# A change to a kernel

A Trainium2 kernel in raw Bass. Each change is traced through the code before it is run; then its result is given, and at the end why.

## The inputs

From the reference program:

~~~python
kernel_name = 'mk_vit_tower_d1_tok_img512_r4_1c4fde'
~~~

The reference program's inputs, by name, type and shape:

~~~text
x: float32 [8, 512, 64, 2]
L0_tok_w1: float32 [64, 8]
L0_tok_w2: float32 [64, 8]
L0_tok_w3: float32 [64, 64]
L0_tok_w4: float32 [64, 8]
L0_tok_w5: float32 [64, 8]
L0_tok_w6: float32 [64, 64]
L0_tok_w7: float32 [64, 8]
L0_tok_w8: float32 [64, 8]
L0_tok_w9: float32 [64, 64]
L0_tok_w10: float32 [64, 8]
L0_tok_w11: float32 [64, 8]
L0_tok_w12: float32 [64, 64]
L0_tok_alpha: float32 [1]
L0_tok_gamma: float32 [1]
L0_attn_norm_g: float32 [128]
L0_attn_norm_b: float32 [128]
L0_attn_W_in: float32 [256, 128]
L0_attn_W_res: float32 [256, 256]
L0_attn_A: float32 [256]
L0_attn_W_B: float32 [256, 128]
L0_attn_w_delta: float32 [128]
L0_attn_b_delta: float32 []
L0_attn_ro_g: float32 [256]
L0_attn_ro_b: float32 [256]
L0_attn_W_ro: float32 [128, 256]
L0_attn_b_ro: float32 [128]
L0_attn_W_gate: float32 [128, 128]
L0_attn_b_gate: float32 [128]
L0_ffn_Wa: float32 [3, 160, 160]
L0_ffn_ba: float32 [3, 160]
L0_ffn_Ws: float32 [3, 160, 160]
L0_ffn_bs: float32 [3, 160]
~~~

## The kernel

This version passes the check below. Parts that the changes do not touch are left out, as marked.

~~~python
from contextlib import ExitStack
import numpy as np
import concourse.bass as bass
from concourse import mybir
F32 = mybir.dt.float32
F16 = mybir.dt.float16
BF16 = mybir.dt.bfloat16
I32 = mybir.dt.int32
ALU = mybir.AluOpType
ACT = mybir.ActivationFunctionType
AX_X = mybir.AxisListType.X
B, L, C = 8, 512, 64
D = C // 8
P = 128
NA = 4
NQ = L // P
NT = NQ * B
H = 256
NH = H // P
# ... lines 20 to 22 left out
AHEAD = 9
# ... lines 24 to 30 left out
COLS_AT = GATE_AT + P + 1
# ... lines 32 to 40 left out
def build(nc, x, w_wall, w_mats, w_rows, out):
    ctx = ExitStack()
    with ctx:
        def sb(name, shape, dt=F32):
            return ctx.enter_context(nc.sbuf_tensor(name, shape, dt))
        def sem(name):
            return ctx.enter_context(nc.semaphore(name))
        ident = sb("ident", [P, P])
        ident16 = sb("ident16", [P, P], F16)
        ballast = sb("ballast", [P, 512], F16)
        ones = sb("ones", [P, P])
        wall = sb("wall", [P, 2 * P + NA * C])
        mats = sb("mats", [P, MATS])
        res_raw = mats[:, 0:NH * H]
        in_raw = mats[:, 512:768]
        b_raw = mats[:, 768:1024]
        ro_raw = mats[:, 1024:1280].rearrange("p (m k) -> p m k", m=NH)
        gate_t = mats[:, GATE_AT:GATE_AT + P + 1]
        a_cols, ro_g_cols, ro_b_cols = (mats[:, COLS_AT + n * NH:COLS_AT + n * NH + NH] for n in range(3))
        cols = mats[:, COLS_AT + 3 * NH:COLS_AT + 3 * NH + 3]
        rows = sb("rows", [P, ROWS])
        a_row, b_ro_row, b_gate_row = rows[:, 0:H], rows[:, H:H + P], rows[:, H + P:H + 2 * P]
        b_delta_col, alpha_col, gamma_col = (rows[:, H + 2 * P + n:H + 2 * P + n + 1] for n in range(3))
        ro_tmp = sb("ro_tmp", [P, H])
# ... lines 65 to 70 stand in the diff
        b_t = sb("b_t", [P, H])
        ro_pair = sb("ro_pair", [P, NH, 2 * P])
        ro_row = sb("ro_row", [P, P])
        ro_s = sb("ro_s", [P, NH, P])
        ys = sb("ys", [P, NH * B, 1 + L])
        early = ys[:, :, :].rearrange("p n t -> p (n t)")
        x_t = early[:, 0:B * L].rearrange("p (b l) -> p b l", b=B)
        wall_sq = early[:, B * L:B * L + 512]
        rounded = early[:, B * L + 512:B * L + 1024].bitcast(F16).rearrange("p (i l) -> p i l", i=2)
        res_abs = early[:, B * L + 1024:B * L + 1536]
# ... lines 81 to 107 left out
        coef = sb("coef", [P, NA])
# ... lines 109 to 127 left out
        carry_id = sb("carry_id", [P, P], F16)
# ... lines 129 to 139 left out
        ssm = keep[:, 0:SSM_LEN].rearrange("p (m q n) -> p m q n", m=NH, q=NQ + 1)
        ssm_b_bar = keep[:, SSM_LEN:SSM_LEN + 2 * P].rearrange("p (s n) -> p s n", s=2)
        r_pre = k32[:, 0:4 * P].rearrange("p (e r n) -> p e r n", e=2, r=2)
        r_act = k32[:, 512:512 + 4 * P].rearrange("p (e r n) -> p e r n", e=2, r=2)
        r_diff = k32[:, 1024:1024 + P]
        r_base = k32[:, 1152:1152 + P]
        PS = ctx.enter_context(nc.psum_tensor("PS", [P, 8, 512], F32))
        PRE = [PS[:, i, :].rearrange("p (r m t b) -> p r m t b", r=REGIONS, m=NH, b=B) for i in range(2)]
        X = [PS[:, 2 + a, :] for a in range(NA)]
# ... lines 149 to 159 stand in the diff
        bounds_ready = sem("bounds_ready")
        mix_ready = sem("mix_ready")
        ro_scaled = sem("ro_scaled")
        ro_summed = sem("ro_summed")
        hi_made = sem("hi_made")
        wt_ready = sem("wt_ready")
        cvec_ready = sem("cvec_ready")
        z_bias_ready = sem("z_bias_ready")
        walls_squared = sem("walls_squared")
        walls_summed = sem("walls_summed")
        squared = sem("squared")
        energy_summed = sem("energy_summed")
        sc_step = sem("sc_step")
        sc_root = sem("sc_root")
        scaled = sem("scaled")
        projected = sem("projected")
        rounded_ready = sem("rounded_ready")
        stacked = sem("stacked")
        scored = sem("scored")
        top_ready = sem("top_ready")
# ... lines 180 to 202 left out
        gate_raw = sem("gate_raw")
# ... lines 204 to 257 left out
        def alone(j):
            return j < AHEAD - 1
        def half_q(c):
            return c // 2
        FIRST_DECAY = NT - AHEAD + 1
# ... lines 263 to 270 left out
        def rest_of_readouts(readout):
            for n in range(IN_SCAN, NT + LAGS - 1):
                for u in range(4):
                    readout(u, n, n % 2, range(max(0, n - NT + 1), LAGS), NT * NH, BODIES, alone=True)
# ... lines 275 to 282 left out
        def _(sp):
# ... lines 284 to 287 left out
            for j in range(0, NT):
                sp.wait_ge(r_out, j + 1)
                sp.dma_start(out_v[:, bass.ds(tile_q(j), 1), bass.ds(j % B, 1), :], gate_all[:, bass.ds(j, 1), :]
# ... lines 291 to 293 left out
        def _(pool):
# ... lines 295 to 302 left out
            g.memset(ident[:, :], 0.0).then_inc(zeros_ready, 1)
            g.memset(ones[:, :], 1.0)
            g.memset(minus_half[:, :], -0.5)
            g.memset(eps_col[:, :], EPS)
            g.memset(shift_rows[:, :], 0.0)
            pool.wait_ge(zeros_ready, 1)
            g.affine_select(out=ident[:, :], in_=ident[:, :], compare_op=ALU.not_equal, fill=1.0, base=0,
                            pattern=[[-1, P]], channel_multiplier=1).then_inc(const_ready, 1)
            pool.wait_ge(const_ready, 1)
            g.tensor_copy(ident16[:, :], ident[:, :]).then_inc(const_ready, 1)
            g.memset(half_col[:, :], 0.5)
# ... lines 314 to 320 stand in the diff
            def root(first, last, n):
                pool.wait_ge(sc_step, n)
                g.tensor_tensor(s_two[:, first:last], s_col[:, first:last], minus_half[:, :].to_broadcast([P, last - first]), ALU.pow
                                ).then_inc(sc_root, 1)
            def work(p, j):
                a = of_a(p, 12 if alone(j) else 9, 2)
                if a is not None:
                    pool.wait_ge(prob_ready, j * NA + a + 1)
                    if j > 0:
                        pool.wait_ge(pv_done, (j - 1) * NA + a + 1)
                    g.tensor_tensor(prob_lo[:, a, :], prob[:, a, :], prob_hi[:, a, :], ALU.subtract).then_inc(prob_lo_ready, 1)
                if p == 21:
                    pool.wait_ge(coef_ready, j + 1)
                    g.tensor_tensor(o_mul[:, :, :], o_sb[:, :, 0:C], coef[:, :].rearrange("p (a o) -> p a o", o=1).to_broadcast([P, NA, C]),
# ... lines 335 to 337 left out
                    g.tensor_tensor(h_all[:, j, :].rearrange("p (g c) -> p g c", c=C), o4[:, :, 0, :], o4[:, :, 1, :], ALU.add
                                    ).then_inc(h_ready, 1)
                if p == 23:
# ... lines 341 to 345 left out
                    var = mean_var[:, s, 1:2]
                    pool.wait_ge(stat_ready, j + 1)
                    if j > 1:
                        pool.wait_ge(gate_raw, j - 1)
                    step(g.tensor_scalar(small[:, s, 0:1], var, 1.0 + EPS, EPS * EPS, ALU.mult, ALU.add), 1)
                    g.tensor_tensor(small[:, s, 1:2], small[:, s, 0:1], minus_half[:, :], ALU.pow).then_inc(norm_ready, 1)
                    step(g.tensor_tensor(small[:, s, 2:3], var, eps_col[:, :], ALU.add), 2)
                    step(g.tensor_tensor(small[:, s, 3:4], small[:, s, 2:3], minus_half[:, :], ALU.pow), 3)
                    pool.wait_ge(norm_ready, j + 1)
# ... lines 355 to 371 stand in the diff
                    tiles_at(work, p, i + AHEAD)
            def readout(u, n, e, active, fed, kept_bodies, alone=False):
                if 4 in active and u == (3 if alone else 0):
                    j = n - 4
                    pool.wait_ge(readout_normed, j + 1 + TWO_FREE)
                    pool.sem_inc(pool_waited, 1)
                    res = gate_all[:, bass.ds(j, 1), :].rearrange("p o n -> p (o n)")
                    g.tensor_tensor(res, res, h_all[:, bass.ds(j, 1), :].rearrange("p o n -> p (o n)"), ALU.add
                                    ).then_inc(r_out, 1)
                if 2 in active and u == 1 and not alone:
                    j = n - 2
                    now = h_all[:, bass.ds(j, 1), :].rearrange("p o n -> p (o n)")
                    pool.wait_ge(r_gelu, j + 1 + TWO_FREE)
                    pool.wait_ge(h2_ready, j + TWO_FREE)
                    g.tensor_tensor(r_diff, r_act[:, e, 0, :], r_act[:, e, 1, :], ALU.subtract).then_inc(r_diff_ready, 1)
                    g.tensor_tensor(r_base, r_act[:, e, 1, :], now, ALU.add).then_inc(r_base_ready, 1)
                if 3 in active and u == (3 if alone else 2):
# ... lines 389 to 393 left out
                    g.tensor_tensor(ln_small[:, s, 0:1], ln_mv[:, s, 1:2], eps_col[:, :], ALU.add).then_inc(ln_var_ready, 1)
# ... lines 395 to 400 left out
                if 1 in active and u == 2:
                    j = n - 1
                    pool.wait_ge(r_stats, j + 1)
                    g.tensor_tensor(r_var[:, :], r_mv[:, :, 1:2].rearrange("p r o -> p (r o)"), r_eps[:, :], ALU.add
# ... lines 405 to 409 left out
                if 2 in active and u == 2 and not alone:
# ... lines 411 to 414 left out
                    g.tensor_tensor(r_diff, r_diff, gate_all[:, bass.ds(j, 1), :].rearrange("p o n -> p (o n)"), ALU.mult
                                    ).then_inc(r_blend, 1)
                    now = h_all[:, bass.ds(j, 1), :].rearrange("p o n -> p (o n)")
# ... lines 418 to 420 left out
                    g.tensor_tensor(now, r_base, r_diff, ALU.add).then_inc(h2_ready, 1)
# ... lines 422 to 430 left out
        def _(act):
            a_ = nc.scalar
            act.dma_start(mats[:, :], w_mats).then_inc(mats_loaded, 16)
            act.dma_start(rows[:, :], w_rows.to_broadcast([P, ROWS])).then_inc(rows_loaded, 16)
            act.preload_act_table(ACT.Exp)
            def square(b):
                act.wait_ge(x_loaded[b], 16)
                a_.activation(h_all[:, b * NQ:b * NQ + NQ, :].rearrange("p n c -> p (n c)"), x_t[:, b, :], ACT.Square, accum_out=energy[:, b:b + 1]).then_inc(squared, 1)
            def evacuate(b, k):
                n = b * 4 + k
                act.wait_ge(projected, n + 1)
                act.wait_ge(scaled, 1 if b < 2 else 2)
                if k < 2:
                    if b > 0:
                        act.wait_ge(stacked, n - 3)
                    a_.activation(rounded[:, k, :], PS[:, n % 2, :], ACT.Identity, scale=sign_s[:, k, b:b + 1],
                                  bias=k_bias[:, :] if k else 0.0).then_inc(rounded_ready, 1)
                else:
                    if n == 2:
                        act.wait_ge(const_ready, 3)
                    v1 = values[:, b * NQ + 2 * (k - 2):b * NQ + 2 * (k - 2) + 2, :, 0:C].rearrange("p n a c -> p (n a) c")
                    a_.activation(v1, PS[:, n % 2, :].rearrange("p (a c) -> p a c", c=C), ACT.Identity, scale=s_col[:, b:b + 1]
                                  ).then_inc(rounded_ready, 1)
            def work(p, j):
                first = 10 if alone(j) else 8
                a = of_a(p, first, 2)
                if a is not None:
# ... lines 458 to 460 left out
                    a_.activation(prob[:, a, :], X[a], ACT.Exp, scale=e_col[:, j % B:j % B + 1])
                a = of_a(p, first + 1, 2)
                if a is not None:
                    if j > 0:
                        act.wait_ge(pv_done, (j - 1) * NA + a + 1)
                    a_.activation(prob_hi[:, a, :], X[a], ACT.Exp, scale=e_col[:, j % B:j % B + 1]).then_inc(prob_ready, 1)
                if p == (21 if alone(j) else 19):
# ... lines 468 to 470 left out
                    a_.copy(o_sb[:, :, :], OUT).then_inc(o_ready, 1)
                if p == (30 if alone(j) or j == NT - 1 else 32):
                    act.wait_ge(gate_raw, j + 1)
                    a_.activation(gate_all[:, j, :], gate_pre[:, :], ACT.Tanh, scale=0.5).then_inc(gate_ready, 1)
            def scan(t, i, r):
                act.wait_ge(pre_ready, i * STEPS + (t + 1))
                pre = PRE[t % 2][:, r, :, t // 2, :]
                a_.activation(y16[:, :].rearrange("p (m b) -> p m b", m=NH), pre, ACT.Tanh, scale=back).then_inc(y16_ready, 1)
                a_.activation(ys[:, :, bass.ds(i * STEPS + (1 + t), 1)].rearrange("p (m b) o -> p m (b o)", m=NH), pre,
# ... lines 480 to 491 stand in the diff
                square(b)
            for j in range(AHEAD):
                for p in range(STEPS):
# ... lines 495 to 501 stand in the diff
            act.reg_load(keep_scale, setup[0:1, 24:25].bitcast(I32))
            for i in range(FIRST_DECAY):
                for t in range(STEPS):
                    scan(t, i, i % REGIONS)
                    tiles_at(work, t, i + AHEAD)
            def decay(n):
                c, m = n // 2, n % 2
                act.wait_ge(spread, 4 * c + 4)
                a_.activation(ssm[:, m, 1 + c // 2, (c % 2) * 4 * P:(c % 2) * 4 * P + 4 * P], PS[:, 4 + c % 2, :], ACT.Exp,
                              scale=a_cols[:, m:m + 1]).then_inc(decayed, 1)
            def readout(u, n, e, active, fed, kept_bodies, alone=False):
                def norm(j, s):
                    act.wait_ge(ln_dev_ready, j + 1 + TWO_FREE)
                    a_.activation(gate_all[:, bass.ds(j, 1), :].rearrange("p o n -> p (o n)"),
                                  h_all[:, bass.ds(j, 1), :].rearrange("p o n -> p (o n)"), ACT.Identity,
# ... lines 517 to 521 left out
                if 2 in active and u == 0 and not alone:
                    gelu(n - 2)
                if 2 in active and u == 1 and alone:
                    gelu(n - 2)
                if 3 in active and u == 3 and not alone:
                    norm(n - 3, 1 - e)
                if 4 in active and u == 2 and alone and n > IN_SCAN:
                    norm(n - 4, e)
                if 1 in active and u == 2:
                    gate = gate_all[:, bass.ds(n - 1, 1), :].rearrange("p o n -> p (o n)")
# ... lines 532 to 550 left out
                for t in range(STEPS):
                    scan(t, i, i % REGIONS)
                    body_readouts(readout, t, i)
            rest_of_readouts(readout)
        @block.vector
        def _(dve):
            v = nc.vector
            n = [0]
            def seq(i):
                n[0] += 1
# ... lines 561 to 566 stand in the diff
                    v.reduce_sum(picked[:, k, :], at[:, :, row:row + size], AX_X)
                seq(v.tensor_scalar(picks[:, 0, 0, 0:1], ident[:, 0:1], 1.0, None, ALU.mult))
                seq(v.reduce_sum(pat[:, :], picked[:, :, :], AX_X))
                v.tensor_scalar(sign[:, :], pat[:, 0:2], 2.0, -1.0, ALU.mult, ALU.add)
                seq(v.tensor_scalar(k_bias[:, :], pat[:, 2:3], SHIFT_UP, None, ALU.mult))
# ... lines 572 to 577 stand in the diff
                size = last - first
                at = slice(first, last)
                dve.wait_ge(energy_summed, group + 1)
                v.tensor_scalar(s_col[:, at], MISC[:, first:last], col_max[:, :], 4.0, ALU.mult, ALU.max).then_inc(sc_step, 1)
                dve.wait_ge(sc_root, group + 1)
                seq(v.tensor_scalar(s_col[:, at].bitcast(I32), s_two[:, at].bitcast(I32), 0x7F800000, None, ALU.bitwise_and))
                seq(v.tensor_scalar(s_col[:, at], s_col[:, at], QKV_UP, None, ALU.mult))
                v.reciprocal(inv_s[:, at], s_col[:, at])
                for k in range(2):
                    v.tensor_scalar(sign_s[:, k, at], s_col[:, at], sign[:, k:k + 1], None, ALU.mult)
                    v.tensor_scalar(pick_s[:, k, at], s_col[:, at], pat[:, k:k + 1], None, ALU.mult)
                seq(v.tensor_tensor(s_two[:, at], s_col[:, at], s_col[:, at], ALU.mult))
                v.tensor_scalar(shift_col[:, at], s_two[:, at], SHIFT / SHIFT_UP, None, ALU.mult)
                v.scalar_tensor_tensor(e_col[:, at], inv_s[:, at], float(D) ** -0.5, inv_s[:, at], ALU.mult, ALU.mult
                                       ).then_inc(scaled, 1)
            def stack(b, k):
                n_ = b * 4 + k
                dve.wait_ge(rounded_ready, n_ + 1)
                if k < 2:
                    out_, exact = (q_stack, k_stack)[k][:, b, :], pick_s[:, k, b:b + 1]
                    v.scalar_tensor_tensor(out_, PS[:, n_ % 2, :], exact, rounded[:, k, :], ALU.mult, ALU.subtract).then_inc(stacked, 1)
                else:
# ... lines 600 to 611 stand in the diff
                seq(v.tensor_scalar(setup[:, 20:22], cols[:, 0:2], -1.0, None, ALU.mult))
# ... lines 613 to 625 stand in the diff
                v.memset(mix[:, 1:2], 1.0)
                seq(v.memset(mix[:, 3:4], 1.0))
                v.memset(y16[:, :], 0.0).then_inc(y16_ready, 1)
# ... lines 629 to 643 stand in the diff
                seq(v.scalar_tensor_tensor(setup[:, 4:5], setup[:, 22:23], 2.0 ** -12, setup[:, 19:20], ALU.mult, ALU.max))
                for one in (setup[:, 4:5], setup[:, 22:23]):
                    seq(v.tensor_scalar(one.bitcast(I32), one.bitcast(I32), 0x7F800000, None, ALU.bitwise_and))
                v.reciprocal(setup[:, 5:6], setup[:, 4:5])
                seq(v.reciprocal(setup[:, 23:24], setup[:, 22:23]))
                v.tensor_scalar(setup[:, 6:7], setup[:, 5:6], WEIGHT_UP * LEAK, None, ALU.mult)
                v.tensor_scalar(setup[:, 7:8], setup[:, 4:5], 1.0 / WEIGHT_UP, None, ALU.mult)
# ... lines 651 to 674 stand in the diff
                if a is not None:
                    dve.wait_ge(scored, j * NA + a + 1)
                    v.reduce_max(top[:, a:a + 1], X[a], AX_X).then_inc(top_ready, 1)
                if p == (8 if alone(j) else 4):
                    if j > 0:
                        dve.wait_ge(shift_turned, j)
                    dve.wait_ge(top_ready, j * NA + NA)
                    rows4 = shift_rows[:, :].rearrange("p (a r) -> p a r", a=NA)
                    hi = rows4[:, :, 0:1].rearrange("p a o -> p (a o)")
                    v.tensor_scalar(hi, top[:, :], 1.0 / SHIFT_UP, shift_col[:, b:b + 1], ALU.mult, ALU.subtract)
                    v.tensor_scalar(shift_raw[:, :], top[:, :], 1.0 / SHIFT_UP, shift_col[:, b:b + 1], ALU.mult, ALU.subtract
                                    ).then_inc(shift_made, 1)
                    dve.wait_ge(shift_made, j + 1)
                    v.tensor_tensor(rows4[:, :, 1:2].rearrange("p a o -> p (a o)"), shift_raw[:, :], hi, ALU.subtract
                                    ).then_inc(shift_ready, 1)
                if p == (8 if alone(j) else 6):
                    dve.wait_ge(shift_turned, j + 1)
                    v.tensor_tensor(q_tile[:, :], TURNED16, q_stack[:, b, q * P:q * P + P], ALU.add).then_inc(q_ready, 1)
                if p == 21:
# ... lines 694 to 698 left out
                    v.reciprocal(coef[:, :], o_sb[:, :, C:C + 1].rearrange("p a o -> p (a o)")).then_inc(inv_ready, 1)
                    dve.wait_ge(inv_ready, j + 1)
                    v.tensor_tensor(coef[:, :], coef[:, :], mix_s[:, b, :], ALU.mult).then_inc(coef_ready, 1)
# ... lines 702 to 706 left out
                if p == 25:
# ... lines 708 to 710 left out
                    v.tensor_scalar(x_hat[:, :], h_all[:, j, :], mean_var[:, s, 0:1], small[:, s, 1:2], ALU.subtract, ALU.mult
                                    ).then_inc(hat_ready, 1)
                if p == 26:
# ... lines 714 to 716 left out
                    v.tensor_copy(x_hat_t[:, :], MISC[:, 0:P]).then_inc(hat_copied, 1)
                if p == 27:
                    dst = xn[:, B:].rearrange("p (q t b) -> p q t b", q=NQ, b=B)
                    v.tensor_scalar(dst[:, q, :, b], MISC[:, 0:P], cols[:, 0:1], cols[:, 1:2], ALU.mult, ALU.add).then_inc(xn_ready, 1)
                if p == 28:
# ... lines 722 to 724 left out
                    v.scalar_tensor_tensor(dst[:, q % 2, :, b], last, -KEEP, now, ALU.mult, ALU.add).then_inc(xd_ready, 1)
                if p == 29:
# ... lines 727 to 730 left out
                    v.tensor_copy(z_all[:, j:j + 1], MISC[:, P:P + 1])
                    v.scalar_tensor_tensor(gate_pre[:, :], MISC[:, 0:P], small[:, s, 5:6], b_gate_row, ALU.mult, ALU.add
                                           ).then_inc(gate_raw, 1)
            def scan(t, i, r):
                n = i * STEPS + (t + 1)
                dve.wait_ge(acted, n)
                v.tensor_tensor(y_lo[:, :], ys[:, :, bass.ds(i * STEPS + (1 + t), 1)].rearrange("p n o -> p (n o)"), y16[:, :],
                                ALU.subtract).then_inc(lo_ready, 1)
                dve.wait_ge(kp_ready, n + 1)
                v.scalar_tensor_tensor(kp_lo[:, :].rearrange("p (m b) -> p m b", m=NH), PRE[t % 2][:, r, :, t // 2, :], setup[:, 24:25],
                                       kp16[:, :].rearrange("p (m b) -> p m b", m=NH), ALU.mult, ALU.subtract
                                       ).then_inc(kp_lo_ready, 1)
            def sigma_row(m, j, at, size, done):
                col = tile_q(j) * P + at
                row = ys[:, bass.ds(m * B + j % B, 1), bass.ds(col + 1, size)].rearrange("p o n -> p (o n)")
                v.tensor_tensor_scan(row, keep_row[:, 0:size], row, ys[:, bass.ds(m * B + j % B, 1), bass.ds(col, 1)]
                                     .rearrange("p o n -> p (o n)"), ALU.mult, ALU.add).then_inc(done, 1)
            def sigma(t, i):
                at = (1, 5) if i >= FIRST_DECAY else (8, 15)
                if i >= B and t in at:
                    dve.wait_ge(sigma_ready, (i - B - B) * NH + NH + ROWS_FREE)
                    sigma_row(at.index(t), i - B, 0, P, sigma_ready)
                if i >= BODIES - NQ and t in (3, 7, 11, 15):
                    n = (i - (BODIES - NQ)) * 4 + t // 4
# ... lines 755 to 772 stand in the diff
            for i in range(FIRST_DECAY):
                for t in range(STEPS):
                    scan(t, i, i % REGIONS)
                    sigma(t, i)
                    tiles_at(work, t, i + AHEAD)
            def ssm_row(s, c):
                at = bass.ds((c % 2) * 4 * P + (s % 4) * P, P)
                return ssm[:, s // 4, bass.ds(half_q(c) + 1, 1), at].rearrange("p o n -> p (o n)")
            def feed(s, c):
# ... lines 782 to 786 left out
                v.scalar_tensor_tensor(ssm_b_bar[:, s % 2, :], ssm_row(s, c), 1.0, PS[:, 6 + s % 2, 0:P],
                                       ALU.subtract, ALU.mult).then_inc(ssm_scaled, 1)
            def recur(s, c):
# ... lines 790 to 794 left out
                v.tensor_tensor_scan(row, row, ssm_b_bar[:, s % 2, :],
                                     ssm[:, m, bass.ds(half_q(c), 1), bass.ds((c % 2) * 4 * P + k * P + P - 1, 1)
                                         ].rearrange("p o n -> p (o n)"), ALU.mult, ALU.add).then_inc(ssm_done, 1)
            def blend(j, e):
                now = h_all[:, bass.ds(j, 1), :].rearrange("p o n -> p (o n)")
                dve.wait_ge(r_gelu, j + 1 + TWO_FREE)
                dve.wait_ge(h2_ready, j + TWO_FREE)
                v.tensor_tensor(r_diff, r_act[:, e, 0, :], r_act[:, e, 1, :], ALU.subtract).then_inc(r_diff_ready, 1)
                v.tensor_tensor(r_base, r_act[:, e, 1, :], now, ALU.add).then_inc(r_base_ready, 1)
                dve.wait_ge(r_diff_ready, j + 1)
                dve.wait_ge(gate_scaled, j + 1)
                v.tensor_tensor(r_diff, r_diff, gate_all[:, bass.ds(j, 1), :].rearrange("p o n -> p (o n)"), ALU.mult
# ... lines 807 to 809 left out
                v.tensor_tensor(now, r_base, r_diff, ALU.add).then_inc(h2_ready, 1)
            def readout(u, n, e, active, fed, kept_bodies, alone=False):
                if 0 in active and alone and n >= NT - B and u < NH:
# ... lines 813 to 815 left out
                if 2 in active and u == 2 and alone:
                    blend(n - 2, e)
                if 3 in active and u == (2 if alone else 0):
# ... lines 819 to 821 left out
                    v.bn_stats(ln_st[:, :], h_all[:, bass.ds(n - 3, 1), :].rearrange("p o n -> p (o n)")).then_inc(ln_stat_a, 1)
                if 3 in active and u == (2 if alone else 1):
# ... lines 824 to 827 left out
                if 1 in active and u == (0 if alone else 1):
                    for r in range(2):
                        dve.wait_ge(read_piece, (n - 1) * 4 + (2 * r + 2) + EIGHT_FREE)
                        v.bn_stats(r_st[:, r, :], PS[:, read_banks(n - 1, 1 - e) + r, 0:H]).then_inc(r_stat_a, 1)
                if 1 in active and u == (1 if alone else 2):
# ... lines 833 to 839 left out
                if 1 in active and u == 3:
# ... lines 841 to 843 left out
                    for r in range(2):
                        last = v.scalar_tensor_tensor(r_pre[:, 1 - e, r, :], PS[:, read_banks(n - 1, 1 - e) + r, H:H + P],
                                                      r_dev[:, 1 - e, r:r + 1], ro_row[:, :], ALU.mult, ALU.add)
                    last.then_inc(readout_scaled, 1)
            dve.wait_ge(gate_raw, NT)
            seq(v.tensor_scalar(z_all[:, :], z_all[:, :], setup[:, 12:13], None, ALU.add))
# ... lines 850 to 855 left out
            v.tensor_tensor(delta[:, :], delta[:, :], sp_tmp[:, 0, :], ALU.add).then_inc(sp_step, 1)
# ... lines 857 to 884 left out
        def _(pe):
            t_ = nc.tensor
            def project(b, k):
                n = b * 4 + k
                bank = PS[:, n % 2, :]
# ... lines 890 to 893 left out
                if k < 2:
                    t_.matmul(bank, wall[:, k * P:k * P + P], x_t[:, b, :], start=True, stop=True).then_inc(projected, 1)
                else:
                    for one in range(2):
                        at = (2 * (k - 2) + one) * P
                        last = t_.matmul(bank[:, one * H:one * H + H], x_t[:, b, at:at + P], wall[:, 2 * P:], start=one == 0, stop=True,
                                         skip_group_check=True)
                    last.then_inc(projected, 1)
            def sum_energy(first, last, group):
                pe.wait_ge(squared, last)
                t_.matmul(MISC[:, first:last], ones[:, :], energy[:, first:last], start=True, stop=True).then_inc(energy_summed, 1)
            def sum_readout():
                pe.wait_ge(ro_scaled, 1)
                pe.wait_ge(stacked, 4 * B)
                for m in range(NH):
                    t_.matmul(PS[:, 0, 0:P], ones[:, :], ro_s[:, m, :], start=m == 0, stop=m == 1, skip_group_check=True)
                for m in range(NH):
# ... lines 911 to 918 stand in the diff
                    return slice(a * ROW, a * ROW + ROW)
                def score(a):
                    if j < B:
                        pe.wait_ge(stacked, b * 4 + 2)
                    if j > 0:
                        pe.wait_ge(prob_ready, (j - 1) * NA + a + 1)
                    t_.matmul(X[a], q_stack[rows(a), b, q * P:q * P + P], k_stack[rows(a), b, :], start=True, stop=True
                              ).then_inc(scored, 1)
                if alone(j):
# ... lines 928 to 933 left out
                if p == (8 if alone(j) else 6):
                    pe.wait_ge(shift_ready, j + 1)
                    t_.transpose(TURNED16, shift_rows[:, :], ident16[:, :]).then_inc(shift_turned, 1)
                if p == (9 if alone(j) else 7):
                    pe.wait_ge(q_ready, j + 1)
                    for k in range(NQ):
                        for a in range(NA):
                            last = t_.matmul(X[a][:, k * P:k * P + P], k_stack[rows(a), b, k * P:k * P + P], q_tile[rows(a), :],
                                             start=k == 0, stop=k == NQ - 1, skip_group_check=True)
                    last.then_inc(turned_ready, 1)
                a = of_a(p, 12 if alone(j) else 11, 2)
                if a is not None:
# ... lines 946 to 950 left out
                    for k in range(NQ):
                        lhs, vals = prob_hi[:, a, k * P:k * P + P], values[:, b * NQ + k, a, :]
                        t_.matmul(OUT[:, a, :], lhs, vals[:, 0:PV], start=a == 0 and k == 0, stop=False, skip_group_check=True)
                        t_.matmul(OUT[:, a, 0:C], lhs, vals[:, PV:VW], start=False, stop=False, skip_group_check=True)
                a = of_a(p, 14 if alone(j) else 12, 2)
                if a is not None:
                    pe.wait_ge(prob_lo_ready, j * NA + a + 1)
                    for k in range(NQ):
                        last = t_.matmul(OUT[:, a, :], prob_lo[:, a, k * P:k * P + P], values[:, b * NQ + k, a, 0:PV], start=False,
                                         stop=a == NA - 1 and k == NQ - 1, skip_group_check=True)
                    last.then_inc(pv_done, 1)
                if p == 26:
                    pe.wait_ge(hat_ready, j + 1)
                    pe.wait_ge(scaled, 2)
                    if j > 0:
                        pe.wait_ge(gate_raw, j)
                    t_.transpose(MISC[:, 0:P], x_hat[:, :], ident[:, :]).then_inc(hat_turned, 1)
                if p == 28:
                    pe.wait_ge(hat_copied, j + 1)
                    pe.wait_ge(xn_ready, j + 1)
                    t_.matmul(MISC[:, 0:P + 1], x_hat_t[:, :], gate_t, start=True, stop=True).then_inc(gated, 1)
            def scan(t, i, r):
                n = i * STEPS + (t + 1)
                dst = PRE[t % 2][:, r, :, t // 2, :]
                def spread_out(wts, st):
                    for k in range(NH):
                        for m in range(NH):
                            t_.matmul(dst[:, m, :], wts[:, k, m * P:m * P + P], st[:, k * B:k * B + B], start=False, stop=False,
                                      skip_group_check=True)
# ... lines 980 to 983 left out
                t_.matmul(dst, carry_id[:, :], kp16[:, :].rearrange("p (m b) -> p m b", m=NH), start=False, stop=False,
                          skip_group_check=True)
# ... lines 986 to 988 left out
                t_.matmul(dst, carry_id[:, :], kp_lo[:, :].rearrange("p (m b) -> p m b", m=NH), start=False, stop=True,
                          skip_group_check=True).then_inc(pre_ready, 1)
            def fill(m, par, i, r):
                src = xd[:, :].rearrange("p (i t two b) -> p i two t b", i=2 * B, two=2, b=B)
                t_.matmul(PRE[par][:, r, m, :, :], in_t[:, m * P:m * P + P],
                          src[:, i % (2 * B), par, :, :],
                          start=r == 0 and m == 0, stop=True, skip_group_check=True)
# ... lines 996 to 999 left out
                if later == 0:
                    if t == 15:
                        fill(0, 0, i + 1, 0)
                        fill(1, 0, i + 1, 0)
                elif 2 <= t <= 5:
                    fill((t - 2) // 2, 1 - t % 2, i + 1, later)
            def scan_body(t, i, r):
                scan(t, i, r)
                if r == 0 and t == 0:
# ... lines 1009 to 1020 stand in the diff
            for j in range(AHEAD):
# ... lines 1022 to 1033 stand in the diff
            for i in range(FIRST_DECAY):
                for t in range(STEPS):
                    if t == 15 and i % REGIONS == REGIONS - 1:
                        pe.wait_ge(xd_ready, min(i + AHEAD, NT))
                    scan_body(t, i, i % REGIONS)
                    tiles_at(work, t, i + AHEAD)
            def feed(s, c):
                m, k = s // 4, s % 4
                pe.wait_ge(ssm_done, c * 8 + (s - 1) + EIGHT_FREE)
                xq = xn[:, B:].rearrange("p (q t b) -> p q b t", q=NQ, b=B)
                t_.matmul(PS[:, 6 + s % 2, 0:P], b_t[:, m * P:m * P + P],
                          xq[:, bass.ds(half_q(c), 1), bass.ds((c % 2) * 4 + k, 1), :].rearrange("p o b t -> p (o b t)"),
                          start=True, stop=True).then_inc(ssm_fed, 1)
            def spread_delta(n):
# ... lines 1048 to 1050 left out
                t_.matmul(PS[:, 4 + c % 2, (n % 4) * P:(n % 4) * P + P], delta[:, n:n + 1].to_broadcast([P, P]), ident[:, :],
                          start=True, stop=True).then_inc(spread, 1)
            def read_one(r, m, j, e):
                bank = PS[:, read_banks(j, e) + r, 0:4 * P].rearrange("p (g n) -> p g n", n=P)
                dst = bank[:, 0:3:2, :] if m == 0 else bank[:, 1:3, :]
                src = ys[:, m * B + j % B, 1 + (j // B) * P:1 + (j // B) * P + P] if r == 0 else ssm[:, m, j // B + 1, (j % B) * P:(j % B) * P + P]
                t_.matmul(dst, src, ro_pair[:, m, :].rearrange("p (g n) -> p g n", n=P),
                          start=m == 0, stop=m == NH - 1, skip_group_check=True).then_inc(read_piece, 1)
            def readout(u, n, e, active, fed, kept_bodies, alone=False):
                if 1 in active and u == 0:
                    read_one(1, 1, n - 1, 1 - e)
                if 0 in active and u == 1:
                    pe.wait_ge(sigma_ready, NH * n + NH + ROWS_FREE)
                    if alone and n == IN_SCAN:
                        pe.wait_ge(ssm_scaled, NT * NH)
                    elif alone and n == IN_SCAN + 1:
                        pe.wait_ge(kp_lo_ready, L + 1)
                    else:
                        pe.wait_ge(readout_scaled, n - (3 if alone else 1) + TWO_FREE)
                    keep_clock(PS[:, read_banks(n, e), :])
# ... lines 1071 to 1073 left out
                if 0 in active and u == 3:
                    pe.wait_ge(ssm_done, fed + EIGHT_FREE)
                    keep_clock(PS[:, read_banks(n, e) + 1, :])
# ... lines 1077 to 1086 left out
            for t in range(STEPS):
# ... lines 1088 to 1095 left out
                keep_clock(PS[:, 2, :])
# ... lines 1097 to 1136 left out
~~~

## The check

Each version is built for the chip and then run in the instruction-level simulator with its race detector on. The run must end, and the outputs must be finite and agree with the reference within bounds. A version can fail by a data race, a semaphore race, a deadlock, NaN or inf, wrong values, a read of memory that it has not written, or a refusal by the build. The simulator fills memory that was never written with NaN and refuses most reads of bytes that still belong to an earlier tile.

## Change 1, to the kernel above

~~~diff
--- before.py
+++ after.py
@@ -65,6 +65,8 @@
         inv_a = sb("inv_a", [P, H])
         mix = sb("mix", [P, NA])
         setup = sb("setup", [P, 32])
+        bound_max = sb("bound_max", [P, 1])
+        bound_diag = sb("bound_diag", [P, 3])
         res_hi = sb("res_hi", [P, NH, H], F16)
         res_lo = sb("res_lo", [P, NH, H], F16)
         in_t = sb("in_t", [P, H])
@@ -149,11 +151,15 @@
         TURNED16 = X[0].bitcast(F16)[:, 0:P]
         OUT = PS[:, 6, 0:NA * PV].rearrange("p (a w) -> p a w", a=NA)
         MISC = PS[:, 7, :]
+        SPREAD = MISC[:, 288:292]
         wall_loaded = sem("wall_loaded")
         mats_loaded = sem("mats_loaded")
         rows_loaded = sem("rows_loaded")
         x_loaded = [sem(f"x_loaded_{b}") for b in range(B)]
         const_ready = sem("const_ready")
+        ballast_ready = sem("ballast_ready")
+        bounds_turned = sem("bounds_turned")
+        bounds_spread = sem("bounds_spread")
         dve_seq = sem("dve_seq")
         zeros_ready = sem("zeros_ready")
         amax_ready = sem("amax_ready")
@@ -314,7 +320,6 @@
             g.memset(minus_one[:, :], -1.0)
             g.memset(xn[:, 0:B], 0.0)
             g.memset(keep_row[:, :], KEEP)
-            g.memset(ballast[:, :], 0.0)
             g.memset(r_eps[:, 0:1], EPS / LEAK ** 2)
             g.memset(r_eps[:, 1:2], EPS)
             g.memset(values[:, :, :, C:PV], 1.0).then_inc(const_ready, 1)
@@ -355,17 +360,10 @@
                     step(g.tensor_tensor(small[:, s, 4:5], small[:, s, 0:1], small[:, s, 1:2], ALU.mult), 4)
                     g.tensor_tensor(small[:, s, 5:6], small[:, s, 4:5], small[:, s, 3:4], ALU.mult).then_inc(gscale_ready, 1)
             root(0, 2, 1)
-            def weights():
-                pool.wait_ge(bounds_ready, 1)
-                g.partition_all_reduce(setup[:, 19:22], setup[:, 16:19], P, bass.bass_isa.ReduceOp.max).then_inc(amax_ready, 1)
-                pool.wait_ge(cvec_ready, 1)
-                g.partition_all_reduce(setup[:, 13:14], setup[:, 11:12], P, bass.bass_isa.ReduceOp.add).then_inc(z_bias_ready, 1)
             for j in range(AHEAD):
                 for p in range(STEPS):
                     if j == 0 and p == 4:
                         root(2, B, 2)
-                    if j == AHEAD - 2 and p == 2:
-                        weights()
                     tiles_at(work, p, j)
             for i in range(FIRST_DECAY):
                 for p in range(STEPS):
@@ -480,12 +478,10 @@
                               ACT.Tanh, scale=back).then_inc(acted, 1)
                 a_.activation(kp16[:, :].rearrange("p (m b) -> p m b", m=NH), pre, ACT.Copy, scale=keep_scale
                               ).then_inc(kp_ready, 1)
-            for b in range(2):
+            for b in range(5):
                 square(b)
             evacuate(0, 0)
             evacuate(0, 1)
-            for b in range(2, 5):
-                square(b)
             evacuate(0, 2)
             evacuate(0, 3)
             for b in range(5, B):
@@ -495,7 +491,7 @@
                     if p in (2, 4, 8, 9) and j + 1 < B:
                         evacuate(j + 1, (2, 4, 8, 9).index(p))
                     tiles_at(work, p, j)
-            act.wait_ge(wt_ready, 1)
+            act.wait_ge(wt_ready, 2)
             back = act.alloc_register("back")
             act.reg_load(back, setup[0:1, 7:8].bitcast(I32))
             keep_scale = act.alloc_register("keep_scale")
@@ -561,6 +557,7 @@
                 i.then_inc(dve_seq, 1)
                 dve.wait_ge(dve_seq, n[0])
             def patterns():
+                v.memset(ballast[:, :], 0.0).then_inc(ballast_ready, 1)
                 dve.wait_ge(const_ready, 1)
                 at = ident[:, :].rearrange("p (a r) -> p a r", a=NA)
                 for k, (row, size) in enumerate(((STACK + 2 * D, D), (STACK + D, D), (0, STACK))):
@@ -572,6 +569,10 @@
             def wall_norms():
                 dve.wait_ge(wall_loaded, 16)
                 v.tensor_tensor(wall_sq, wall[:, :], wall[:, :], ALU.mult).then_inc(walls_squared, 1)
+                dve.wait_ge(mats_loaded, 16)
+                seq(v.tensor_scalar(res_abs, res_raw, -1.0, None, ALU.mult))
+                seq(v.tensor_tensor(res_abs, res_abs, res_raw, ALU.max))
+                v.reduce_max(setup[:, 16:17], res_abs, AX_X)
                 dve.wait_ge(walls_summed, 1)
                 seq(v.reduce_max(col_max[:, :], X[0], AX_X))
             def scales(first, last, group):
@@ -600,12 +601,7 @@
                     vals = values[:, b * NQ + 2 * (k - 2):b * NQ + 2 * (k - 2) + 2, :, :].rearrange("p n a w -> p (n a) w")
                     v.scalar_tensor_tensor(vals[:, :, PV:VW], PS[:, n_ % 2, :].rearrange("p (a c) -> p a c", c=C), s_col[:, b:b + 1],
                                            vals[:, :, 0:C], ALU.mult, ALU.subtract).then_inc(stacked, 1)
-            def prepare_weights():
-                dve.wait_ge(mats_loaded, 16)
-                dve.wait_ge(rows_loaded, 16)
-                seq(v.tensor_scalar(res_abs, res_raw, -1.0, None, ALU.mult))
-                seq(v.tensor_tensor(res_abs, res_abs, res_raw, ALU.max))
-                v.reduce_max(setup[:, 16:17], res_abs, AX_X)
+            def weight_bounds():
                 seq(v.tensor_scalar(ro_tmp[:, :], in_raw, -1.0, None, ALU.mult))
                 seq(v.tensor_tensor(ro_tmp[:, :], ro_tmp[:, :], in_raw, ALU.max))
                 v.reduce_max(setup[:, 17:18], ro_tmp[:, :], AX_X)
@@ -613,13 +609,18 @@
                 seq(v.tensor_tensor(setup[:, 20:22], setup[:, 20:22], cols[:, 0:2], ALU.max))
                 v.scalar_tensor_tensor(setup[:, 18:19], setup[:, 20:21], NORM_MAX, setup[:, 21:22], ALU.mult, ALU.add
                                        ).then_inc(bounds_ready, 1)
+                v.tensor_tensor(setup[:, 11:12], cols[:, 1:2], cols[:, 2:3], ALU.mult).then_inc(cvec_ready, 1)
+                dve.wait_ge(bounds_turned, 1)
+                seq(v.reduce_max(bound_max[0:3, :], X[1][0:3, 0:P], AX_X))
+                v.tensor_scalar(bound_diag[0:3, :], ident[0:3, 0:3], bound_max[0:3, :], None, ALU.mult).then_inc(amax_ready, 1)
+            def prepare_weights():
+                dve.wait_ge(rows_loaded, 16)
                 seq(v.tensor_scalar(inv_a[:, :], a_row, 1e-8, None, ALU.add))
                 seq(v.reciprocal(inv_a[:, :], inv_a[:, :]))
                 v.scalar_tensor_tensor(b_t[:, :], b_raw, -1.0, inv_a[:, :], ALU.mult, ALU.mult)
                 for m in range(NH):
                     last = v.tensor_scalar(ro_s[:, m, :], ro_raw[:, m, :], ro_g_cols[:, m:m + 1], None, ALU.mult)
                 last.then_inc(ro_scaled, 1)
-                v.tensor_tensor(setup[:, 11:12], cols[:, 1:2], cols[:, 2:3], ALU.mult)
                 v.tensor_tensor(gate_t[:, P:P + 1], cols[:, 0:1], cols[:, 2:3], ALU.mult)
                 v.tensor_copy(mix[:, 0:1], alpha_col)
                 v.tensor_copy(mix[:, 2:3], gamma_col)
@@ -629,15 +630,16 @@
                 v.memset(y_lo[:, :], 0.0).then_inc(lo_ready, 1)
                 v.memset(kp16[:, :], 0.0).then_inc(kp_ready, 1)
                 v.memset(kp_lo[:, :], 0.0).then_inc(kp_lo_ready, 1)
-                v.memset(coef[:, :], 0.0).then_inc(cvec_ready, 1)
             def mixes():
                 dve.wait_ge(scaled, 2)
                 dve.wait_ge(const_ready, 3)
                 for b in range(B):
                     last = v.tensor_scalar(mix_s[:, b, :], mix[:, :], inv_s[:, b:b + 1], None, ALU.mult)
                 last.then_inc(mix_ready, 1)
-            def weights_out():
-                dve.wait_ge(amax_ready, 1)
+            def weight_scales():
+                dve.wait_ge(bounds_spread, 1)
+                seq(v.tensor_copy(setup[:, 19:22], SPREAD[:, 0:3]))
+                v.tensor_tensor(setup[:, 12:13], SPREAD[:, 3:4], b_delta_col, ALU.add).then_inc(z_bias_ready, 1)
                 seq(v.tensor_tensor(setup[:, 22:23], setup[:, 20:21], setup[:, 21:22], ALU.mult))
                 seq(v.scalar_tensor_tensor(setup[:, 22:23], setup[:, 22:23], P / H, setup[:, 19:20], ALU.mult, ALU.add))
                 seq(v.tensor_scalar(setup[:, 22:23], setup[:, 22:23], 2.0 ** -100, None, ALU.max))
@@ -651,24 +653,23 @@
                 v.tensor_scalar(setup[:, 8:9], setup[:, 5:6], WEIGHT_UP, None, ALU.mult)
                 seq(v.tensor_scalar(setup[:, 25:26], setup[:, 22:23], WEIGHT_UP / CARRY_UP, None, ALU.mult))
                 seq(v.tensor_scalar(setup[:, 25:26], setup[:, 25:26], setup[:, 5:6], None, ALU.mult))
-                v.tensor_scalar(carry_id[:, :], ident[:, :], setup[:, 25:26], None, ALU.mult)
                 seq(v.tensor_scalar(setup[:, 24:25], setup[:, 23:24], CARRY_UP * KEEP, None, ALU.mult))
                 seq(v.tensor_scalar(setup[:, 24:25], setup[:, 24:25], setup[:, 7:8], None, ALU.mult))
-                dve.wait_ge(projected, 4 * B)
-                dve.wait_ge(scored, 2 * NA)
-                v.memset(ys[:, :, 0:1], 0.0)
+            def weight_parts():
+                v.tensor_scalar(carry_id[:, :], ident[:, :], setup[:, 25:26], None, ALU.mult)
                 hi, lo = (one[:, :, :].rearrange("p k m -> p (k m)") for one in (res_hi, res_lo))
                 v.tensor_scalar(hi, res_raw, setup[:, 6:7], None, ALU.mult).then_inc(hi_made, 1)
                 v.tensor_scalar(in_t[:, :], in_raw, setup[:, 8:9], None, ALU.mult)
+                dve.wait_ge(hi_made, 1)
+                v.scalar_tensor_tensor(lo, res_raw, setup[:, 6:7], hi, ALU.mult, ALU.subtract).then_inc(wt_ready, 1)
+            def readout_weights():
+                dve.wait_ge(projected, 4 * B)
+                v.memset(ys[:, :, 0:1], 0.0)
                 dve.wait_ge(ro_summed, 1)
                 for m in range(NH):
                     v.tensor_copy(ro_pair[:, m, 0:P], ident[:, :])
                     v.scalar_tensor_tensor(ro_pair[:, m, P:2 * P], PS[:, 0, 0:P], -1.0 / H, ro_s[:, m, :], ALU.mult, ALU.add)
-                v.tensor_tensor(ro_row[:, :], PS[:, 0, P:2 * P], b_ro_row, ALU.add)
-                dve.wait_ge(z_bias_ready, 1)
-                v.tensor_tensor(setup[:, 12:13], setup[:, 13:14], b_delta_col, ALU.add)
-                dve.wait_ge(hi_made, 1)
-                v.scalar_tensor_tensor(lo, res_raw, setup[:, 6:7], hi, ALU.mult, ALU.subtract).then_inc(wt_ready, 1)
+                v.tensor_tensor(ro_row[:, :], PS[:, 0, P:2 * P], b_ro_row, ALU.add).then_inc(wt_ready, 1)
             def work(p, j):
                 b, q, s = j % B, j // B, j % 2
                 a = of_a(p, *((1, 2) if alone(j) else (0, 1)))
@@ -755,18 +756,23 @@
                     sigma_row(n % NH, NT - B + n // NH, 0, P // 2, sigma_half)
             patterns()
             wall_norms()
+            weight_bounds()
             scales(0, 2, 0)
-            prepare_weights()
             for k in range(4):
                 stack(0, k)
             for j in range(AHEAD):
                 for p in range(STEPS):
                     if j == 0 and p == 4:
                         scales(2, B, 1)
-                    if j == 0 and p == 6:
+                    if j == 0 and p == 14:
                         mixes()
-                    if j == AHEAD - 1 and p == 4:
-                        weights_out()
+                    if j == 0 and p == 12:
+                        prepare_weights()
+                        weight_scales()
+                    if j == 2 and p == 14:
+                        weight_parts()
+                    if j == AHEAD - 2 and p == 6:
+                        readout_weights()
                     if p in (2, 5, 9, 10) and j + 1 < B:
                         stack(j + 1, (2, 5, 9, 10).index(p))
                     tiles_at(work, p, j)
@@ -911,8 +917,8 @@
                     last = t_.matmul(PS[:, 0, P:2 * P], ro_b_cols[:, m:m + 1].to_broadcast([P, P]), ro_raw[:, m, :], start=False, stop=m == 1,
                                      skip_group_check=True)
                 last.then_inc(ro_summed, 1)
-            def keep_clock(bank):
-                t_.matmul(bank, ident16[:, :], ballast[:, :], start=True, stop=True, skip_group_check=True)
+            def keep_clock(bank, size=512):
+                t_.matmul(bank[:, 0:size], ident16[:, :], ballast[:, 0:size], start=True, stop=True, skip_group_check=True)
             def work(p, j):
                 b, q = j % B, j // B
                 def rows(a):
@@ -1009,12 +1015,26 @@
                     fill(0, 1, i, 0)
                     fill(1, 1, i, 0)
                 fills(t, i, r)
-            pe.wait_ge(const_ready, 1)
+            def weight_bounds():
+                pe.wait_ge(bounds_ready, 1)
+                t_.matmul(X[1][0:3, 0:P], setup[:, 16:19], ident[:, :], start=True, stop=True).then_inc(bounds_turned, 1)
+                pe.wait_ge(amax_ready, 1)
+                pe.wait_ge(cvec_ready, 1)
+                t_.matmul(SPREAD[:, 0:3], ones[0:3, :], bound_diag[0:3, :], start=True, stop=True, skip_group_check=True)
+                t_.matmul(SPREAD[:, 3:4], ones[:, :], setup[:, 11:12], start=False, stop=True, skip_group_check=True
+                          ).then_inc(bounds_spread, 1)
+            pe.wait_ge(const_ready, 2)
+            pe.wait_ge(ballast_ready, 1)
+            for n in range(7):
+                keep_clock(X[2])
             pe.wait_ge(walls_squared, 1)
             t_.matmul(X[0], ones[:, :], wall_sq, start=True, stop=True).then_inc(walls_summed, 1)
             project(0, 0)
             project(0, 1)
             sum_energy(0, 2, 0)
+            weight_bounds()
+            for n in range(10):
+                keep_clock(X[2])
             project(0, 2)
             project(0, 3)
             pe.wait_ge(const_ready, 3)
@@ -1022,12 +1042,19 @@
                 for p in range(STEPS):
                     if j == 0 and p == 3:
                         sum_energy(2, B, 1)
-                    if j == AHEAD - 1 and p == 1:
+                    if j == AHEAD - 2 and p == 1:
                         sum_readout()
                     if p in (1, 3, 5, 7) and j + 1 < B:
                         project(j + 1, (1, 3, 5, 7).index(p))
+                    if p in (8, 9, 14, 15) and alone(j):
+                        if j > 0:
+                            pe.wait_ge(gate_raw, j if p > 13 else j - 1)
+                        else:
+                            pe.wait_ge(sc_step, 2)
+                        keep_clock(MISC, 256)
+                        keep_clock(MISC, 256)
                     tiles_at(work, p, j)
-            pe.wait_ge(wt_ready, 1)
+            pe.wait_ge(wt_ready, 2)
             pe.wait_ge(xd_ready, B)
             fill(0, 0, 0, 0)
             fill(1, 0, 0, 0)
~~~

### Trace

1. Hunks in order.
- New SBUF tensors `bound_max` [P,1], `bound_diag` [P,3].
- `SPREAD = MISC[:, 288:292]` (bank 7); semaphores `ballast_ready`, `bounds_turned`, `bounds_spread`.
- Pool loses the `ballast` memset and `weights()` (two all-reduces, waits on `bounds_ready` and `cvec_ready`, increments of `amax_ready` and `z_bias_ready`).
- ACT: squares 0..4 precede `evacuate(0,0)`; `wt_ready` wait becomes 2.
- DVE: `ballast` memset; `res_abs` work moves into `wall_norms`; new `weight_bounds` reads X[1] (bank 3); `weight_scales` reads SPREAD; `weights_out` splits into `weight_scales`, `weight_parts`, `readout_weights`; call sites move.
- PE: `keep_clock` gains `size`; new `weight_bounds` writes X[1] and SPREAD; filler matmuls on X[2] (bank 4) and MISC[:, 0:256]; `sum_readout` moves to j=7; `wt_ready` wait becomes 2.

2. Start-up cycle? DVE: memset `ballast`, `walls_squared`, waits `walls_summed`, `bounds_ready`, `cvec_ready`, waits `bounds_turned`, increments `amax_ready`, then `scales(0,2,0)` waits `energy_summed>=1`. PE: `const_ready>=2`, `ballast_ready`, `walls_squared`, project(0,0), project(0,1), `sum_energy` (needs `squared>=2`, loads only), `bounds_ready`, `amax_ready`. Each wait has its increment earlier on the other engine. The waits inside `project` are left out. No cycle appears in the printed lines.

3. Are the operands of the bounds matmul complete? `t_.matmul(X[1][0:3, 0:P], setup[:, 16:19], ident...)` waits only on `bounds_ready`, attached to the write of `setup[:, 18:19]`. Columns 16 and 17 come from unsignalled `reduce_max` ops. Column 16 is followed by `seq(v.reduce_max(col_max...))`, column 17 by `seq(...setup[:, 20:22]...)`. The Trainium skill, "PSUM — Partial Sum Buffer", calls the VectorE queue strict FIFO, and the increment fires on completion of the later op. `in_raw` and `cols` sit under `mats_loaded`, now waited in `wall_norms`. Covered.

4. Shapes and values. lhsT [128,3] against `ident` [128,128] gives out [3,128], the transpose. `reduce_max` gives three maxima, `bound_diag` their diagonal after a `seq`, and `ones[0:3,:]`ᵀ·diag spreads them to 128 partitions. The second matmul has `start=False` on column 291. The first cleared the bits of bank 7 on all four quadrants and set only 288..290, so it overwrites with the partition sum of `setup[:, 11:12]`. Same quantities as the removed all-reduces.

5. Bank 3 reuse. DVE reads X[1] before `amax_ready`; PE waits on it before any `score(1)`. Bank 4 fillers precede `score(2)` on the PE queue, and matmuls complete in order. Both close.

6. Bank 7 at start-up. PE order: `sum_energy(0,2,0)` writes MISC[:, 0:2] and increments `energy_summed` to 1; then the X[1] matmul; then `pe.wait_ge(amax_ready, 1)`; then two matmuls into MISC[:, 288:292]. DVE order: the `bound_diag` op increments `amax_ready`, and the very next call is `scales(0, 2, 0)`: `dve.wait_ge(energy_summed, group + 1)`, already met, then `v.tensor_scalar(s_col[:, at], MISC[:, first:last], ...)`. One event, `amax_ready`, releases both the PE writes to bank 7 and the DVE read of bank 7. Does anything order them? `scales` waits on `energy_summed` and `sc_root` only, never `bounds_spread`. PE's `weight_bounds` waits on `amax_ready` and `cvec_ready`, never `sc_step`. Both accesses span partitions 0..127. The columns are disjoint (0:2 against 288:292), but the Trainium skill, "PSUM — Partial Sum Buffer", states that a TensorE write and a VectorE read on one bank × quadrant collide even on disjoint columns, and that guarding must be by bank. This pair is unordered on every schedule and starts nearly together: a PSUM bank conflict.

7. Bank 7 in trip j=0. PE at p=8, 9, 14, 15: `pe.wait_ge(sc_step, 2)`, then `keep_clock(MISC, 256)` writes columns 0:256. `sc_step` reaches 2 at the MISC read in `scales(2,B,1)`, so that read is ordered. DVE at p=12 runs `weight_scales`, reading `SPREAD[:, 0:3]` and `SPREAD[:, 3:4]` after `bounds_spread`. Against the p=14 filler: PE's own waits at p=12 include `prob_ready`-side work from ACT; nothing printed reports DVE's p=12. `z_bias_ready` is incremented there, and no printed line waits on it any more. Against the p=9 filler: DVE's p=9, 10 `stack(1,2)`, `stack(1,3)` follow projections of p=5, 7, and `q_tile` follows the p=8 transpose, which comes after the p=8 fillers but before those of p=9. So the SPREAD read is unordered with the p=9 and p=14 fillers: a second bank 7 conflict. The data survive, since `start=True` clears bits only and 256 < 288.

8. Fillers for j>0. At p=8, 9 the wait is `gate_raw >= j-1`; at p=14, 15 it is `gate_raw >= j`. At j=1, p=8 the wait is 0. Tile 0's MISC life: transpose at p=26, copy and `xn` reads at 26, 27, matmul at 28, reads at 29 ending in `gate_raw`. If STEPS is 16, as the tests `t == 15` suggest, p=26..29 of tile j-1 fall at p=10..13 of trip j. Then p=8, 9 fillers precede that transpose on PE, and p=14 waits for tile j-1's last read. At j=7, p=14 waits for 7, tile 6. `tiles_at` and STEPS are left out; under that reading the counts agree.

9. `prepare_weights` moves to j=0, p=12. It writes `mix`, and `mixes()` at p=14 reads it. `seq(v.memset(mix[:, 3:4], 1.0))` lies between. The removed `coef` memset: `coef` is written by `v.reciprocal` before its reads. `mix_ready` arrives at p=14, before p=21. No fault.

10. `setup` columns. `setup[:, 19:22]` is rewritten by DVE after `bounds_spread`; PE's reads of 16:19 and 11:12 are complete by then. `setup[:, 12:13]` is read after `gate_raw >= NT`. `weight_parts` at j=2 reads 25, 6, 8, each followed by `seq` steps; `lo` waits on `hi_made`. Sound.

11. `ys[:, :, 0:1]` memset aliases `early`: offsets n·513, n=0..15, up to 7695. `x_t` 0..4095 is read by PE (`projected >= 32`) and ACT squares, which precede evacuations that DVE stacks. `rounded` spans 4608..5119 and holds 9·513=4617. At j=7, p=6 all stacks ended in j=6, p=10 on DVE itself. The dropped `scored >= 2*NA` wait is passed by DVE's own `scored` waits of earlier tiles. Closed.

12. `sum_readout` at j=7, p=1 waits `stacked >= 32`, reached at j=6, p=10; `ro_summed` precedes DVE's j=7, p=6. `wt_ready` receives two DVE increments, at j=2 and j=7, and both printed waiters ask for 2. No ambiguity.

13. Weighing. No deadlock, unwritten read or wrong value follows from the printed lines. Step 6 gives an unordered PE write and DVE read of bank 7 on every schedule, met in the prologue; step 7 repeats it in trip 0. The remaining doubt is whether the detector judges by bank or by bytes, since both pairs touch disjoint columns and the offset 288 keeps the values intact. The check lists a PSUM bank conflict as a data race, so the forecast is failure by that conflict.

Verdict before the run: it fails with a data race (chance of passing: 42 in 100).

### Result

The version failed with a data race.

~~~text
PsumBankConflict: PSUM bank conflict (core 0): PE WRITE(PS) and the earlier DVE READ(PS) both use PSUM bank 7, partitions 0-31, and nothing orders them: the earlier instruction is DVE instruction #23 and engine PE is only synchronized with DVE instructions through #22.
Prior Instruction I-5108 : DVE TensorScalarPtr wait:S[energy_summed]>=1 out=[dt.float32@sc_set:[[64, 128], [1, 2]]] in=[dt.float32@PS_set+3584:[[4096, 128], [1, 2]], dt.float32@col_max_set:[[1, 128], [1, 1]], 4] op0=AluOpType.mult reverse0=False op1=AluOpType.max reverse1=False apply_transpose=False is_tensor_scalar_addr=False is_scalar_tensor_tensor=False is_tensor_tensor_scan=False negate_second_output=False  update:S[sc_step]++1
Current Instruction I-9824 :  PE Matmult wait:S[cvec_ready]>=1 out=[dt.float32@PS_set+3872:[[4096, 128], [1, 3]]] in=[dt.float32@bound_diag_set:[[3, 3], [1, 3]], dt.float32@ones_set:[[128, 3], [1, 128]]] start_tensor_calc=True stop_tensor_calc=True tile_size=(32, 128) tile_position=(0, 0) 
~~~

## Trying a fix

Step 6 found it: DVE instruction #23, updating `sc_step`, is the `scales(0, 2, 0)` read; PE is synchronized only through #22, and I-9824 writes `SPREAD` in bank 7. Step 7 names the same slip between the later `SPREAD` reads and fillers; both need ordering by `sc_step`.

~~~diff
--- before.py
+++ after.py
@@ -580,4 +580,8 @@
                 at = slice(first, last)
                 dve.wait_ge(energy_summed, group + 1)
+                if group == 1:
+                    dve.wait_ge(bounds_spread, 1)
+                    seq(v.tensor_copy(setup[:, 19:22], SPREAD[:, 0:3]))
+                    seq(v.tensor_copy(setup[:, 13:14], SPREAD[:, 3:4]))
                 v.tensor_scalar(s_col[:, at], MISC[:, first:last], col_max[:, :], 4.0, ALU.mult, ALU.max).then_inc(sc_step, 1)
                 dve.wait_ge(sc_root, group + 1)
@@ -638,7 +642,5 @@
                 last.then_inc(mix_ready, 1)
             def weight_scales():
-                dve.wait_ge(bounds_spread, 1)
-                seq(v.tensor_copy(setup[:, 19:22], SPREAD[:, 0:3]))
-                v.tensor_tensor(setup[:, 12:13], SPREAD[:, 3:4], b_delta_col, ALU.add).then_inc(z_bias_ready, 1)
+                v.tensor_tensor(setup[:, 12:13], setup[:, 13:14], b_delta_col, ALU.add).then_inc(z_bias_ready, 1)
                 seq(v.tensor_tensor(setup[:, 22:23], setup[:, 20:21], setup[:, 21:22], ALU.mult))
                 seq(v.scalar_tensor_tensor(setup[:, 22:23], setup[:, 22:23], P / H, setup[:, 19:20], ALU.mult, ALU.add))
@@ -1021,4 +1023,5 @@
                 pe.wait_ge(amax_ready, 1)
                 pe.wait_ge(cvec_ready, 1)
+                pe.wait_ge(sc_step, 1)
                 t_.matmul(SPREAD[:, 0:3], ones[0:3, :], bound_diag[0:3, :], start=True, stop=True, skip_group_check=True)
                 t_.matmul(SPREAD[:, 3:4], ones[:, :], setup[:, 11:12], start=False, stop=True, skip_group_check=True
~~~

PE now writes `SPREAD` after the first energy read. The copies follow `energy_summed >= 2` and precede the second `sc_step` increment, for which every trip-0 filler waits. DVE reaches `sc_step` 1 needing only the earlier `energy_summed`, so no cycle arises. Column 13 is likely free, having held the old bias sum. The second energy matmul clears bits but leaves the `SPREAD` data. The remaining risk is a hidden fault in the moved code or left-out waits. Chance of passing: 77 in 100.

The patched version passed the check.

The run confirms that the patched version passes in the simulator; it was not run on a chip. The patch cures the named fault. The `SPREAD` matmuls now wait for the first energy read, giving up that overlap. The copies for step 7 were not tested alone, and "likely free" rests on left-out lines. "needing only the earlier `energy_summed`" is false: counted from the start, DVE also waits on `bounds_turned`, among others. PE raises `bounds_turned` before its new wait, so that wait closes no cycle.

## Why change 1 failed

The Trainium skill, "PSUM — Partial Sum Buffer", gives the rule: two engines must not touch one bank × quadrant unordered, even on disjoint columns. Before the change the next printed bank 7 write was `sum_energy(2, B, 1)`, which waits for `squared >= 8`. ACT raised the last three squares only after `evacuate(0, 0)` had waited for `scaled`, which DVE raises after its first `MISC` read, so the two were ordered.

A chip would be harmed when the two accesses overlap: the skill reports `PSUM_COLLISION`, status 1004, and mostly wrong read data.

The trace in hindsight. Step 6 decided it and named the reported pair. Its phrase "waits on `energy_summed` and `sc_root` only" is false: `scales` also waits on `dve_seq` through `seq`; ahead of the `MISC` read the sole wait is `energy_summed`, so the finding stands. Its claim that `amax_ready` "releases both" accesses is false too: it releases PE alone, and the DVE read simply follows the increment in DVE's own queue. Step 13's "the offset 288 keeps the values intact", like step 7's "The data survive", holds for the stored bytes alone: by the PSUM page a colliding read mostly returns wrong data. The result settles step 13's doubt: for two engines in one PSUM bank, the detector judges by bank and quadrant, not bytes. Step 13's "The check lists a PSUM bank conflict as a data race" is false: the check names a data race and never mentions PSUM banks; only the result shows that such a conflict is counted as one. Step 7's conflict was never reported: the first run stopped before it, and the patched version orders those reads as well. Its remark on PE's p=12 waits rested on left-out lines. Step 8 guessed STEPS = 16; steps 2 and 9 leaned on unprinted waits. Step 2's "Each wait has its increment earlier on the other engine" is false as written: `const_ready` comes from Pool and `squared` from ACT.

To carry over. When a change adds an access to spare columns of a PSUM bank already in use, list every access by another engine to that bank in the quadrants it touches, and find the wait or chain of waits that orders each pair. An increment that releases one engine does not order that engine's access against what the raising engine does next.
